# A change to a kernel

A Trainium2 kernel in raw Bass. Each change is traced through the code before it is run; then its result is given, and at the end why.

## The inputs

From the reference program:

~~~python
kernel_name = 'mk_early_fusion_embed_d1_tok_img256_r4_73974f'
~~~

The reference program's inputs, by name, type and shape:

~~~text
x: float32 [64, 64, 64, 3]
x_txt: int32 [64, 77]
L0_tok_fc0_w: float32 [3, 32]
L0_tok_fc0_b: float32 [32]
L0_tok_ln0_g: float32 [32]
L0_tok_ln0_b: float32 [32]
L0_tok_w1r: float32 [4, 32, 32, 12, 12]
L0_tok_w1i: float32 [4, 32, 32, 12, 12]
L0_tok_w2r: float32 [4, 32, 32, 12, 12]
L0_tok_w2i: float32 [4, 32, 32, 12, 12]
L0_tok_conv_w: float32 [4, 32, 32]
L0_tok_conv_b: float32 [4, 32]
L0_tok_ln_g: float32 [4, 32]
L0_tok_ln_b: float32 [4, 32]
L0_tok_fc1_w: float32 [32, 128]
L0_tok_fc1_b: float32 [128]
L0_tok_fc2_w: float32 [128, 64]
L0_tok_fc2_b: float32 [64]
L0_tok_fc3_w: float32 [64, 1]
L0_tok_fc3_b: float32 [1]
L0_txt_token_emb: float32 [8000, 64]
L0_txt_instr_emb: float32 [1024, 64]
L0_txt_arg_emb: float32 [1024, 64]
L0_txt_gamma: float32 [64]
L0_txt_beta: float32 [64]
L0_attn_W_qkv: float32 [192, 64]
L0_attn_W_proj: float32 [64, 64]
L0_attn_b_proj: float32 [64]
L0_attn_temperature: float32 [1]
L0_ffn_route_id: int32 [64]
L0_ffn_Wi: float32 [128, 64]
L0_ffn_bi: float32 [128]
L0_ffn_Wr: float32 [2, 16, 128, 128]
L0_ffn_br: float32 [2, 16, 128]
L0_ffn_Ws: float32 [2, 1, 128, 128]
L0_ffn_bs: float32 [2, 1, 128]
L0_ffn_Wo: float32 [64, 128]
L0_ffn_bo: float32 [64]
~~~

## The kernel

This version passes the check below. Parts that the changes do not touch are left out, as marked.

~~~python
import numpy as np
import concourse.bass as bass
from concourse import mybir
from contextlib import ExitStack, nullcontext
F32 = mybir.dt.float32
I32 = mybir.dt.int32
ALU = mybir.AluOpType
ACT = mybir.ActivationFunctionType
AX = mybir.AxisListType
IMGS, Y, X, C = 64, 64, 64, 32
PAIRS = IMGS // 2
KX, KYH = 12, 12
KY = 2 * KYH
MODES = KYH * KX
# ... lines 15 to 18 left out
TRIG = 2 * KX
# ... lines 20 to 23 left out
XCH = 4
WCH = MODES // COUPLES
ROWBUFS = 6
def at_least(eng, sem, value):
    if isinstance(value, int) and value <= 0:
        return
    eng.wait_ge(sem, value)
def waits_apart(eng, passed):
    eng.sem_inc(passed, 1)
# ... lines 33 to 43 left out
def behind(i, p, j, lag, per):
    n, j = divmod(per * p + j - lag, per)
    i, p = i + n // 2, n % 2
    if isinstance(i, int) and not 0 <= i < COUPLES:
        return None
    return i, p, j
def token_network(nc, t, tokens):
    with ExitStack() as ctx:
        def sb(name, shape, dt=F32):
            return ctx.enter_context(nc.sbuf_tensor(name, shape, dt))
        def sem(name):
            return ctx.enter_context(nc.semaphore(name))
        h_dram = nc.dram_tensor("h_scratch", [PAIRS, 128, 16 * 128], F32).ap()
        g_dram = nc.dram_tensor("g_scratch", [KY, 2, IMGS, 2, 6 * CH * 2], F32).ap()
        wsb = sb("wsb", [128, MODES, 2, C])
        xsb = sb("xsb", [128, MODES, IMGS])
# ... lines 60 to 72 left out
        sums, root, inv, step = ([sb(f"{n}{h}", [128, 2, 16]) for h in range(2)] for n in ("sums", "root", "inv", "step"))
        wmean = sb("wmean", [128, WCH, 2])
        gs = [flat[:, 768 * n:768 * n + 768].rearrange("p (g b s a c) -> p g b s a c", g=2, b=2, s=2, c=CH)
              for flat in (*(tile[:].rearrange("p u c v r -> p (u c v r)") for tile in hp), asb[1][:].rearrange("p x c s -> p (x c s)"))
              for n in range(2)]
        xin = [sb(f"xin{p}", [128, 2, 128]) for p in range(2)]
# ... lines 79 to 85 stand in the diff
        a2 = [sb(f"a2{k}", [128, 2, 512]) for k in range(2)]
        a2h = [a2, [sb(f"a2h{k}", [128, 2, 512]) for k in range(2)]]
        hst = [wsb[:, 16 * p:16 * p + 16].rearrange("p m s c -> p (m s c)") for p in range(2)]
        ident = sb("ident", [128, 128])
        d1 = sb("d1", [128, 2, 2 * KX, 2])
        cy = sb("cy", [128, KY])
# ... lines 92 to 101 left out
        wgram = sb("wgram", [128, 1 + XCH, C])
        wgm = sb("wgm", [128, 1 + XCH])
        gprod = sb("gprod", [128, XCH, C])
        gram = sb("gram", [128, XCH])
        pick = sb("pick", [128, XCH + 32])
        quad = sb("quad", [128, 2, XCH, 16])
        prod = [sb(f"prod{h}", [128, 2, XCH, 16]) for h in range(2)]
        f0x = sb("f0x", [128, 2, 4 * C])
        f0xm = sb("f0xm", [128, 4, 2])
        lnp = sb("lnp", [128, 2])
        stem_gb = sb("stem_gb", [128, 4])
# ... lines 113 to 131 left out
        rows1 = [(slice(0, C), by_row(a1[:].rearrange("p y n -> p (y n)"))), (slice(C, TH), a2_rows[0][:, 0:TH - C])]
        rows2 = [(slice(0, 9), a2_rows[0][:, 7:16]), (slice(9, 25), a2_rows[1]), (slice(25, TH), more)]
        ps = ctx.enter_context(nc.psum_tensor("ps", [128, 8, 512], F32))
        def is_last(s):
            return isinstance(s, int) and s == LAYERS
# ... lines 137 to 149 stand in the diff
        xin_ones = sem("xin_ones")
        small_step = sem("small_step")
        passed = sem("passed")
        zeroed = sem("zeroed")
        consts_ready = sem("consts_ready")
# ... lines 155 to 161 left out
        prod_ready = sem("prod_ready")
# ... lines 163 to 172 left out
        t_ready = sem("t_ready")
# ... lines 174 to 180 left out
        a_ready = sem("a_ready")
        x_psr = sem("x_psr")
        x_ready = sem("x_ready")
# ... lines 184 to 210 left out
        loads = [(wgram, t["fc0g"]), (pick, t["pick"]), (f0x, t["fc0x"]), (cb, t["conv_b"]), (cw, t["conv_w"]), (gbx, t["gbx"]), (lnp, t["lnp"]), (stem_gb, t["stem_gb"]),
# ... lines 212 to 220 left out
        def where(i, p, h, lag):
            c = behind(i, p, h, lag, 2)
# ... lines 223 to 227 left out
        def load_rows(eng, b, g, c):
            src = g_dram[:, c, bass.ds(2 * g, 2)].rearrange("k m b n -> k (m b n)")
            eng.dma_start(gin[64 * c:64 * c + KY].rearrange("k m s a c -> k (m s a c)"), src).then_inc(gt_in[b], 16)
            for n in range(2):
                eng.dma_start(gin[64 * c + 32:64 * c + 32 + KY, :, n].rearrange("k m a c -> k m (a c)"),
                              src.rearrange("k (m s n) -> k m s n", m=4, s=2)[:, :, 1 - n]).then_inc(gt_in[b], 16)
        def store_rows(eng, s, e, j):
            for b in range(2):
                eng.wait_ge(gs_ready[b], KY // 2 * (s - 1) + e + 1)
            waits_apart(eng, passed)
# ... lines 238 to 240 left out
        def all_stored(eng, s):
            for n in range(ROWBUFS):
                eng.wait_ge(g_out[n], 32 * (KY // 2 // ROWBUFS) * s)
            waits_apart(eng, passed)
        def z_part(tile, c, n):
            return tile[0:64 + 2 * TRIG].rearrange("k e (c n) -> k c e n", n=16)[:, c:c + n]
        def z_part_last(tile, c, n):
            return tile[0:64 + 2 * TRIG].rearrange("k e (v c r) -> k c (e v) r", v=2, r=8)[:, c:c + n]
# ... lines 249 to 251 left out
        def _(sp):
            for dst, src in loads:
                sp.dma_start(dst[:], src[:]).then_inc(const_in, 16)
# ... lines 255 to 259 left out
            def load_xp(i, p):
                sp.dma_start(xp[p][:, :, 0:XCH - 1].rearrange("p u k v r -> p u (k v r)"), t["xp"][bass.ds(2 * i + p, 1)]
# ... lines 262 to 266 left out
            for dst, src in late_loads:
                sp.dma_start(dst[:], src[:]).then_inc(late_in, 16)
            for dst, name in ((state[:], "state"), (pos, "pos"), (txt_gb[:], "txt_gb")):
                sp.dma_start(dst, t[name]).then_inc(txt_in, 16)
            sp.wait_ge(zeroed, 1)
            def load_w(s, i):
                if not (isinstance(i, int) and i == 0 and isinstance(s, int) and s == 0):
                    sp.wait_ge(w_cent, s * COUPLES + i)
                    waits_apart(sp, passed)
# ... lines 276 to 279 left out
            def store_h(s, g, h):
                sp.wait_ge(hc_ready, 4 * rank(s, g) + 2 * h + 2)
                waits_apart(sp, passed)
# ... lines 283 to 286 left out
            def stem_step(i, p, h):
                g = 2 * i + p
                if behind(i, p, h, 0, 2):
                    if p == 0 and h == 0:
                        load_w(0, i)
                    if h == 1 and (nxt := behind(i, p, 0, -4, 2)):
                        sp.wait_ge(main_ready, 2 * rank(0, g) + 2)
                        waits_apart(sp, passed)
                        load_x(nxt[0], nxt[1])
                if h == 0 and not (isinstance(i, int) and g == 0) and behind(i, p, h, 0, 2) and (nxt := behind(i, p, h, -2, 2)):
                    sp.wait_ge(norm_ready, 4 * g)
                    waits_apart(sp, passed)
# ... lines 299 to 305 left out
            def between(s, final):
                for h in range(2):
                    sp.wait_ge(h_out[h], 16 * PAIRS * s)
                waits_apart(sp, passed)
# ... lines 310 to 317 left out
                waits_apart(sp, passed)
                load_both(1 if final else 0, 1)
            def layer_pass(s):
                between(s, False)
                def step(i, p, h):
                    g = 2 * i + p
                    if p == 0 and h == 0 and behind(i, p, h, 0, 2):
                        load_w(s, i)
                    if nxt := where(i, p, h, -2):
                        sp.wait_ge(main_ready, 2 * rank(s, g) + h + 1)
                        waits_apart(sp, passed)
                        load_h(0, *nxt)
                    if h == 1 and behind(i, p, h, 0, 2) and (nxt := where(i, p, 0, -4)):
                        sp.wait_ge(gt_ready, rank(s, g) + 1 - PAIRS + 1)
                        waits_apart(sp, passed)
# ... lines 333 to 338 left out
            def last_pass(s):
                between(s, True)
                def step(i, p, h):
                    g = 2 * i + p
                    if behind(i, p, h, 0, 2) and (nxt := where(i, p, h, -4)):
                        if h == 0:
                            sp.wait_ge(gt_ready, rank(s, g) + 1 - PAIRS + 1)
                            waits_apart(sp, passed)
                            load_both(p, nxt[0])
                        sp.wait_ge(main_ready, 2 * rank(s, g) + h + 1)
                        waits_apart(sp, passed)
                        load_h(p, *nxt)
                    if h == 0 and (c := behind(i, p, 1, 4, 2)):
                        n = 2 * c[0] + c[1]
                        sp.wait_ge(hst_ready, 2 * n + 2)
                        waits_apart(sp, passed)
# ... lines 355 to 363 left out
                    if isinstance(i, int) and i == COUPLES - 1 and p == 0 and h == 0:
# ... lines 365 to 375 left out
        def _(pe):
            pe.wait_ge(const_in, NCONST)
            pe.wait_ge(consts_ready, CONSTS)
            def keep_awake(bank, columns, count):
                for _ in range(count):
                    if columns > 128:
                        moving = ident[:].unsqueeze(1).to_broadcast([128, columns // 128, 128])
                    else:
                        moving = ident[:, 0:columns]
# ... lines 385 to 391 stand in the diff
                                 ).then_inc(main_ready, 1)
            def widen(s, b, g, h):
                q = 2 * rank(s, g) + h
                pe.wait_ge(norm_ready, 2 * q if is_last(s) else 2 * q - 2)
                if h == 0:
# ... lines 397 to 401 left out
                for u in range(2):
                    k = slice(64 * u, 64 * u + 2 * TRIG)
                    nc.tensor.matmul(main_ps(s, h, u), ex[k], zb[b][k, h, :],
                                     start=True, stop=False, skip_group_check=True, tile_position=(64 * u, 0))
            def conv(s, b, g, h):
                if is_last(s):
                    pe.wait_ge(h_in[b][h], 16 * ((LAYERS - 1) * PAIRS * (1 - b) + (g - b) // 2 + 1) if isinstance(g, int)
# ... lines 409 to 411 left out
                if isinstance(g, int) and g == 0 and h == 0:
                    pe.wait_ge(cw_ready, s)
                waits_apart(pe, passed)
                for r in range(8):
                    for u in range(2):
                        for m in range(2):
                            k = slice(64 * u, 64 * u + 64)
                            last = nc.tensor.matmul(main_ps(s, h, u)[64 * m:64 * m + 64, r:512:8],
                                                    hc[b][k, 8 * h + r, 64 * m:64 * m + 64], cwl[k],
                                                    start=False, stop=True, skip_group_check=True,
                                                    tile_position=(64 * u, 64 * m))
                last.then_inc(main_ready, 1)
            def modes(z, b, k, col):
                for c in range(2):
                    for u in range(2):
                        rows = slice(64 * c, 64 * c + 64)
                        last = nc.tensor.matmul(z[c][64 * u:64 * u + 2 * TRIG, 32 * col:32 * col + 32],
                                                gt[b][rows, k].rearrange("k n s a -> k (n s a)"), dyi[rows, u, :],
                                                start=True, stop=True, tile_position=(64 * c, 64 * u))
                return last
            def i1(s, g, first, end):
                if first == 0:
                    pe.wait_ge(gt_ready, rank(s, g) - PAIRS + 1)
                    pe.wait_ge(x_ready, PAIRS * s if isinstance(g, int) and g < 3 else rank(s, g) - 2)
                    waits_apart(pe, passed)
# ... lines 437 to 440 left out
            def i1_last(b, g, h, e):
                if h == 0 and e == 0:
                    pe.wait_ge(gt_ready, rank(LAYERS, g) - PAIRS + 1)
                if isinstance(g, int):
                    at_least(pe, zl_ready, 8 * g + 4 * h + 2 * e)
                waits_apart(pe, passed)
# ... lines 447 to 449 left out
            def turn(s, b, g, h, k):
# ... lines 451 to 453 left out
                for a in range(4):
                    src = hp[b][:, :, :, :, 8 * h + 4 * k + a].rearrange("p u c v -> p (u c v)")
                    last = nc.tensor.transpose(t_mid[:, 128 * a:128 * a + 128], src, ident[:])
                last.then_inc(t_ready, 1)
            def turn_last(g, h, k):
# ... lines 459 to 461 left out
                for a in range(4):
                    src = zt[h][:].rearrange("p u (n r) -> p (u n) r", r=8)[:, :, 2 * a + k]
                    last = nc.tensor.transpose(t_last[:, 128 * a:128 * a + 128], src, ident[:])
                last.then_inc(t_ready, 1)
            def f1(s, b, g, j):
                if j == 0:
                    pe.wait_ge(hp_ready, 4 * rank(s, g) + 4)
                pe.wait_ge(a_ready, 4 * rank(s, g) + j)
                for k in range(8):
                    for a in range(2):
                        for u in range(2):
                            row = 64 * a + 32 * u
                            last = nc.tensor.matmul(a_ps[row:row + 32, 2 * TRIG * k:2 * TRIG * k + 2 * TRIG],
                                                    hp[b][:, u, 8 * j + k].rearrange("p v r -> p (v r)"),
                                                    d1[:, a].rearrange("p x s -> p (x s)"),
                                                    start=True, stop=True, tile_position=(0, row))
                last.then_inc(a_psr, 1)
            def f2(s, b, g, m):
                if m == 0:
                    pe.wait_ge(a_ready, 4 * rank(s, g) + 4)
                    at_least(pe, x_ready, rank(s, g))
                for a in range(6):
                    for c in range(2):
                        o = KY * (6 * m + a)
                        last = nc.tensor.matmul(x_ps[64 * c:64 * c + 64, o:o + KY],
                                                asb[b][:, KX * m + 2 * a + c].rearrange("y c s -> y (c s)"),
                                                cy[:], start=True, stop=True, tile_position=(0, 64 * c))
                if m == 1:
                    last.then_inc(x_psr, 1)
            def turn_x(b, g, h):
# ... lines 492 to 498 stand in the diff
                last.then_inc(hx_psr, 1)
# ... lines 500 to 509 stand in the diff
                for k in range(XCH):
                    for a in range(2):
                        for u in range(2):
                            row = 64 * a + 32 * u
                            last = nc.tensor.matmul(ax_ps[row:row + 32, 2 * TRIG * k:2 * TRIG * k + 2 * TRIG],
                                                    hx[b][:, u, k].rearrange("p v r -> p (v r)"),
                                                    d1[:, a].rearrange("p x s -> p (x s)"),
                                                    start=True, stop=True, tile_position=(0, row))
# ... lines 518 to 523 stand in the diff
                            row = 64 * m + 32 * c
                            last = nc.tensor.matmul(xk_ps[row:row + 2 * XCH, KY * a:KY * a + KY],
                                                    asx[:, KX * m + 2 * a + c].rearrange("y k s -> y (k s)"),
                                                    cy[:], start=True, stop=True, tile_position=(0, row))
                last.then_inc(xk_psr, 1)
# ... lines 529 to 534 stand in the diff
                last.then_inc(x_psr, 1)
            def stem():
# ... lines 537 to 546 stand in the diff
                        f1_x(c[1], 2 * c[0] + c[1])
                    if c := behind(i, p, h, 2, 2):
                        turn_x(c[1], 2 * c[0] + c[1], h)
                    if h == 0 and (c := where(i, p, h, 3)):
                        f2_x(c[0])
                    if h == 1 and (c := where(i, p, h, 4)):
# ... lines 553 to 555 left out
            def layer(s):
                def where_older(g):
                    return nullcontext() if isinstance(g, int) else pe.If(g >= 2)
                def where_next(g):
                    return nullcontext() if isinstance(g, int) else pe.If(g < PAIRS - 1)
                def step(g):
                    edge = isinstance(g, int)
# ... lines 563 to 571 left out
                    if drain:
                        keep_awake(z_mid[0], 256, 1)
# ... lines 574 to 578 left out
                    if drain:
                        keep_awake(z_mid[0], 256, 1)
                    if old:
                        turn(s, 0, g - 1, 0, 1)
                    if drain:
                        keep_awake(z_mid[0], 512, 1)
# ... lines 585 to 590 left out
                    for j, piece in enumerate(((0, 6), (6, 11), (11, 16))):
# ... lines 592 to 594 left out
                        if drain:
                            keep_awake(z_mid[0], 128, 2)
# ... lines 597 to 600 left out
                    if edge and g == 0:
                        keep_awake(ps[:, 7, :], 512, 3)
                    if edge and g == PAIRS + 1:
                        keep_awake(z_mid[0], 256, 1)
# ... lines 605 to 613 left out
            def mix(s):
                before = KY // 2 * (s - 1)
                pe.wait_ge(x_ready, PAIRS * s)
                pe.wait_ge(w_cent, COUPLES * s)
                pe.wait_ge(hc_ready, 4 * PAIRS * s)
                waits_apart(pe, passed)
                for e in range(KY // 2):
                    if e >= 4:
                        for b in range(2):
                            pe.wait_ge(gs_ready[b], before + e - 3)
                        waits_apart(pe, passed)
                    for a in range(6):
                        for j in range(2):
                            for b in range(2):
                                k, mode = slice(64 * b, 64 * b + 64), KY * a + 2 * e + j
                                last = nc.tensor.matmul(
                                    ps[64 * j:64 * j + 64, 2 * (e % 4) + b, 64 * a:64 * a + 64],
                                    xsb[k, mode, :], wsb[k, mode].rearrange("k s c -> k (s c)"),
                                    start=True, stop=True, tile_position=(64 * b, 64 * j))
                    last.then_inc(mix_ready, 1)
                pe.wait_ge(gs_ready[0], before + KY // 2 - 3)
                waits_apart(pe, passed)
                keep_awake(ps[:, 0, :], 512, 6)
                for b in range(2):
                    pe.wait_ge(gs_ready[b], KY // 2 * s)
                waits_apart(pe, passed)
            def fc1_rows(g, h, k):
# ... lines 641 to 644 left out
                for y in range(4):
                    rows = slice(32 * y, 32 * y + 32)
                    last = nc.tensor.matmul(f1_ps[:, y, :], fc1[rows],
                                            ho[h][rows, 4 * k:4 * k + 4, :].rearrange("c a n -> c (a n)"),
                                            start=True, stop=True, tile_position=(32 * y, 0))
                last.then_inc(f1_psr, 1)
            def batches_before(g, h, k):
                n = 8 * g + 4 * h + 2 * k + 16
                return min(n, 8 * PAIRS) if isinstance(n, int) else n
            def fc2_rows(g, h, k):
                n = 4 * g + 2 * h + k
                for u in range(2):
                    pe.wait_ge(a1_ready, 2 * n + u + 1)
                    for v in range(2):
                        last = nc.tensor.matmul(f2_ps[64 * v:64 * v + 64, u, :], fc2[:], a1[:, 2 * u + v, :],
                                                start=True, stop=True, tile_position=(0, 64 * v))
                last.then_inc(f2_psr, 1)
            def fc3_rows(g, h):
                pe.wait_ge(a2_ready, 4 * g + 2 * h + 2)
                at_least(pe, hst_ready, 2 * g + h)
                for k in range(2):
                    for u in range(2):
                        row = 32 * (2 * k + u)
                        last = nc.tensor.matmul(f3_ps[row:row + 32], fc3[:], a2h[h][k][:, u, :],
                                                start=True, stop=True, tile_position=(0, row))
# ... lines 670 to 672 left out
            def last_pass(s):
                def step(i, p, h):
                    g = 2 * i + p
                    heads, c, nxt = where(i, p, h, 2), where(i, p, h, 1), where(i, p, h, -2)
                    for k in range(2):
                        if heads:
                            fc1_rows(*heads, k)
                        if k == 0 and behind(i, p, h, 0, 2):
# ... lines 681 to 705 left out
        def _(act):
            act.wait_ge(const_in, NCONST)
            act.wait_ge(consts_ready, CONSTS)
            def square(s, g, h, u):
# ... lines 710 to 712 left out
                if is_last(s):
                    dst = sql[u][:, :, 0:C, :].rearrange("p v c r -> p v (c r)")
                else:
                    dst = sq[u][:, 0:C, :].rearrange("p (v c) n -> p v (c n)", v=2)
                nc.scalar.activation(dst, main_ps(s, h, u).rearrange("p (v n) -> p v n", v=2), ACT.Square
                                     ).then_inc(sq_ready, 1)
            def gelu(s, g, h, u):
                if u == 0 and h == 0:
                    act.wait_ge(a_psr, 4 * rank(s, g))
                if u == 0 and h == 1:
                    act.wait_ge(t_ready, 4 * rank(s, g))
                act.wait_ge(zt_ready, 4 * (rank(s, g) - PAIRS) + 2 * h + u + 1)
                nc.scalar.activation(hp_unit(0, h, u), zt[h][:, u].rearrange("p (n r) -> p n r", r=8), ACT.Gelu
                                     ).then_inc(hp_ready, 1)
            def hc_copy(s, g, h, k):
                if k == 0:
                    at_least(act, h_out[h], 16 * rank(s, g))
# ... lines 730 to 736 stand in the diff
            def stem_root(g, h):
                act.wait_ge(var_ready, 4 * g + 2 * h + 2)
                nc.scalar.activation(root[h][:], sums[h][:], ACT.Sqrt).then_inc(root_ready, 1)
            def affine(g, h, k):
                act.wait_ge(t_ready, 4 * rank(LAYERS, g) + 2 * h + k + 1)
                nc.scalar.activation(ho[h][:, 4 * k:4 * k + 4].rearrange("p a n -> p (a n)"), t_last, ACT.Identity,
                                     bias=lnp[:, 1:2], scale=lnp[:, 0:1]).then_inc(hc_ready, 1)
            def a_copy(s, b, g, j):
                act.wait_ge(a_psr, 4 * rank(s, g) + j + 1)
                nc.scalar.copy(asb[b][:, :, 8 * j:8 * j + 8, :].rearrange("p x g s -> p g x s"),
                               a_ps.rearrange("p (g x s) -> p g x s", g=8, s=2)).then_inc(a_ready, 1)
            def z_copy(s, g):
                act.wait_ge(z_psr, rank(s, g) - PAIRS + 1)
                nc.scalar.copy(z_part(zb[0], CH, CH), z_mid[1][0:64 + 2 * TRIG].rearrange("k (c e n) -> k c e n", c=CH, e=2)
                               ).then_inc(zb_ready[1], 1)
            def x_copy(s, g):
                act.wait_ge(x_psr, rank(s, g) + 1)
                dst = xsb[:, :, bass.ds(2 * g, 2)]
                if s is STEM:
                    nc.scalar.activation(dst, xs_ps.rearrange("p m k -> p k m"), ACT.Copy, scale=stem_gb[:, 2:3]).then_inc(x_ready, 1)
                else:
                    nc.scalar.copy(dst, x_ps.rearrange("p (m k) -> p k m", m=2)).then_inc(x_ready, 1)
            def coefficients(s, g, n):
                if n == 0:
                    act.wait_ge(gt_in[0], 96 * (rank(s, g) - PAIRS + 1))
                dst, src = gt[0][:, :, :, n, :], gin[:, :, n].rearrange("k m a c -> k c m a")
                if n == 0:
                    nc.scalar.copy(dst, src)
                else:
                    nc.scalar.activation(dst, src, ACT.Copy, scale=side[:]).then_inc(gt_ready, 1)
            def hx_copy(g, h):
                act.wait_ge(hx_psr, 2 * g + h + 1)
                at_least(act, t_ready, 4 * g + 2 * h - 2)
                nc.scalar.copy(hxT[h], hx_ps).then_inc(hx_ready, 1)
            def ax_copy(g):
                act.wait_ge(a_psr, g + 1)
                at_least(act, xk_psr, g)
                nc.scalar.copy(asx.rearrange("p x k s -> p k x s"), ax_ps.rearrange("p (k x s) -> p k x s", k=XCH, s=2)
                               ).then_inc(a_ready, 1)
            def xk_copy(g):
                act.wait_ge(xk_psr, g + 1)
                at_least(act, x_psr, g)
                nc.scalar.copy(xk, xk_ps).then_inc(xk_ready, 1)
            def stem():
                def step(i, p, h):
# ... lines 782 to 784 left out
                    if behind(i, p, h, 0, 2):
# ... lines 786 to 797 left out
                act.sem_inc(a_ready, 3 * PAIRS)
# ... lines 799 to 839 left out
            def mix(s):
                for e in range(KY // 2):
                    stored(act, s, e)
                    act.wait_ge(mix_ready, KY // 2 * (s - 1) + e + 1)
                    nc.scalar.copy(gs[e % ROWBUFS][:, :, 1], by_group(ps[:, 2 * (e % 4) + 1, 0:KX * C])).then_inc(gs_ready[1], 1)
# ... lines 845 to 852 left out
            def gelu1(g, h, k):
                act.wait_ge(f1_psr, 4 * g + 2 * h + k + 1)
                for u in range(2):
                    nc.scalar.activation(a1[:, 2 * u:2 * u + 2, :], f1_ps[:, 2 * u:2 * u + 2, :], ACT.Gelu, bias=fc1b[:]
                                         ).then_inc(a1_ready, 1)
            def gelu2(g, h, k):
                act.wait_ge(f2_psr, 4 * g + 2 * h + k + 1)
                at_least(act, f3_psr, 2 * g + h - 1)
                nc.scalar.activation(a2h[h][k][:], f2_ps, ACT.Gelu, bias=fc2b[:]).then_inc(a2_ready, 1)
            def last_pass(s):
                def step(i, p, h):
                    heads, c = where(i, p, h, 2), where(i, p, h, 1)
                    for k in range(2):
                        if heads:
                            gelu1(*heads, k)
                        if k == 0 and behind(i, p, h, 0, 2):
# ... lines 869 to 891 left out
        def _(dve):
            def text_rows():
# ... lines 894 to 911 left out
                for half in range(2):
                    k, r, w = TH * half, slice(64 * half, 64 * half + 64), TH if half == 0 else TXT - TH
                    for m, src in enumerate((state[r, k:k + w], add[b][r, PAD + k:PAD + k + w], args[r, k:k + w])):
                        v.tensor_copy(idx[r, m, 0:w], src).then_inc(idx_ready, 1)
# ... lines 916 to 950 left out
            small = [(cb[:], cbm[:], [64, LAYERS, C]),
                     (cw[:, 0:LAYERS - 1].rearrange("p l (c v) -> p l v c", v=2), cwm[:, 0:LAYERS - 1], [128, LAYERS - 1, 2, C]),
                     (cw[:, LAYERS - 1].rearrange("p (v c) -> p v c", v=2), cwm[:, LAYERS - 1], [128, 2, C]),
                     (wgram[:], wgm[:], [128, 1 + XCH, C]),
                     (f0x[:].rearrange("p w (a c b) -> p (w a) b c", a=2, b=2), f0xm[:], [128, 4, 2, C])]
# ... lines 956 to 964 left out
            nc.vector.tensor_tensor(gprod[:], wgram[:, 1:1 + XCH], wgram[:, 0:1].to_broadcast([128, XCH, C]), ALU.mult
# ... lines 966 to 969 left out
            nc.vector.tensor_tensor(gram[:], gram[:], pick[:, 32:32 + XCH], ALU.add).then_inc(small_step, 1)
            dve.wait_ge(small_step, steps + 3)
            wide = [128, 2, XCH, 16]
# ... lines 973 to 976 left out
            for p in range(2):
                nc.vector.memset(xp[p][:, :, XCH - 1], 1.0).then_inc(consts_ready, 1)
# ... lines 979 to 981 left out
            nc.vector.tensor_scalar(stem_gb[:, 3:4], stem_gb[:, 3:4], float(Y * X), None, ALU.mult).then_inc(consts_ready, 1)
            for gain in (gbx[:, :, 0, :], lnp[:, 0:1], stem_gb[:, 0:1], stem_gb[:, 2:3]):
                nc.vector.tensor_scalar(gain, gain, float(np.sqrt(C)), None, ALU.mult).then_inc(consts_ready, 1)
            nc.vector.memset(ps[:, 4:8, :], 0.0).then_inc(consts_ready, 1)
# ... lines 986 to 988 left out
            def reduce(s, g, h, u):
# ... lines 990 to 992 left out
                if is_last(s):
                    dst, src = var[u][:].rearrange("p (v r) -> p v r", v=2), sql[u][:].rearrange("p v c r -> p v r c")
                else:
                    dst, src = var[u][:], sq[u][:].rearrange("p c n -> p n c")
                nc.vector.tensor_reduce(dst, src, axis=AX.X, op=ALU.add).then_inc(var_ready, 1)
            def normalise(s, g, h, u):
                n = 4 * rank(s, g) + 2 * h + u
                dve.wait_ge(rstd_ready, n + 1)
                if is_last(s):
                    dve.wait_ge(t_ready, 2 * (2 * rank(s, g) + h) - 2)
                    by_px = lambda tile: tile.rearrange("p (v c r) -> p v c r", v=2, c=C)
                    scale = rstd[u][:].rearrange("p (v r) -> p v r", v=2).unsqueeze(2).to_broadcast([128, 2, C, 8])
                else:
                    at_least(dve, hp_ready, n - 3)
                    by_px = lambda tile: tile.rearrange("p (c n) -> p c n", c=C)
                    scale = rstd[u][:].unsqueeze(1).to_broadcast([128, C, 16])
                nc.vector.tensor_tensor(by_px(zt[h][:, u]), by_px(main_ps(s, h, u)), scale, ALU.mult).then_inc(norm_ready, 1)
            def by_input(tile, h):
                return tile.rearrange("p u k v r -> p u (k v) r")[:, :, :, 8 * h:8 * h + 8]
            def quad_form(i, p, h):
# ... lines 1013 to 1017 left out
                nc.vector.tensor_tensor(prod[h][:].rearrange("p u k (v r) -> p u (k v) r", v=2),
                                        quad_ps(h).rearrange("p (u k r) -> p u k r", u=2, r=8), by_input(xp[p], h), ALU.mult
                                        ).then_inc(prod_ready, 1)
                dve.wait_ge(prod_ready, q + 1)
# ... lines 1022 to 1037 left out
            def stem_normalise(i, p, h):
# ... lines 1039 to 1043 left out
                for u in range(2):
                    part = (slice(None), u, slice(None), slice(None), slice(8 * h, 8 * h + 8))
                    nc.vector.tensor_tensor(hx[p][part], xp[p][part],
                                            inv[h][:, u].rearrange("p (v r) -> p v r", v=2).unsqueeze(1)
                                            .to_broadcast([128, XCH, 2, 8]), ALU.mult).then_inc(norm_ready, 1)
# ... lines 1049 to 1055 left out
            def bias(s, g, h, u):
# ... lines 1057 to 1060 left out
            def z_copy(s, g):
                dve.wait_ge(z_psr, rank(s, g) - PAIRS + 1)
                nc.vector.tensor_copy(z_part(zb[0], 0, CH), z_mid[0][0:64 + 2 * TRIG].rearrange("k (c e n) -> k c e n", c=CH, e=2)
                                      ).then_inc(zb_ready[0], 1)
            def z_copy_last(b, g, h, e):
                dve.wait_ge(zl_psr, 4 * g + 2 * h + e + 1)
                for c in range(2):
                    nc.vector.tensor_copy(z_part_last(zb[b], CH * c + 8 * h + 4 * e, 4),
                                          z_last[c][0:64 + 2 * TRIG].rearrange("k (c n r) -> k c n r", c=4, r=8)
                                          ).then_inc(zl_ready, 1)
            def coefficients(b, g):
                dve.wait_ge(gt_in[b], 48 * (g - b) + 96 + 96 * (LAYERS - 1) * PAIRS * (1 - b))
                for n in range(2):
                    dst, src = gt[b][:, :, :, n, :], gin[:, :, n].rearrange("k m a c -> k c m a")
                    if n == 0:
                        nc.vector.tensor_copy(dst, src)
                    else:
                        nc.vector.tensor_scalar(dst, src, side[:], None, ALU.mult).then_inc(gt_ready, 1)
            def w_sum(s, i):
                dve.wait_ge(w_in, 16 * (COUPLES * s + i + 1))
                if not (isinstance(i, int) and i == 0 and s is STEM):
# ... lines 1082 to 1084 left out
            def stem():
                def step(i, p, h):
                    old = behind(i, p, h, 1, 2)
                    here = behind(i, p, h, 0, 2)
# ... lines 1089 to 1102 left out
            def layer(s):
                def even(i, p):
                    here, old = where(i, p, 0, 0), where(i, p, 0, 1)
                    if old:
                        normalise(s, *old, 0)
                        gain(s, *old, 0)
                        bias(s, *old, 0)
                    if here:
                        reduce(s, *here, 0)
                    if old:
                        normalise(s, *old, 1)
                        gain(s, *old, 1)
                        bias(s, *old, 1)
                    if here:
                        reduce(s, *here, 1)
                def odd(i, p):
                    here, old = where(i, p, 1, 0), where(i, p, 1, 1)
                    if old:
                        normalise(s, *old, 0)
                        gain(s, *old, 0)
                        bias(s, *old, 0)
# ... lines 1124 to 1133 left out
                    if old:
                        bias(s, *old, 1)
# ... lines 1136 to 1138 left out
            def last_pass(s):
                def step(i, p, h):
# ... lines 1141 to 1144 left out
                    if behind(i, p, h, 0, 2):
# ... lines 1146 to 1148 left out
                    if behind(i, p, h, 0, 2):
# ... lines 1150 to 1156 left out
                    if isinstance(i, int) and i == 1 and p == 0:
                        text_end(h)
                    if isinstance(i, int) and i == 1 and p == 1 and h == 0:
# ... lines 1160 to 1166 left out
            def mix(s):
                for e in range(KY // 2):
                    stored(dve, s, e)
                    dve.wait_ge(mix_ready, KY // 2 * (s - 1) + e + 1)
                    copy = nc.vector.tensor_copy(gs[e % ROWBUFS][:, :, 0], by_group(ps[:, 2 * (e % 4), 0:KX * C]))
# ... lines 1172 to 1179 left out
            dve.wait_ge(x_ready, PAIRS)
            nc.vector.tensor_scalar(xsb[:, 0, :], xsb[:, 0, :], stem_gb[:, 3:4], None, ALU.add).then_inc(dc_ready, 1)
# ... lines 1182 to 1197 left out
        def _(pool):
# ... lines 1199 to 1204 left out
            def w_centre(s, i):
                k = COUPLES * s + i
                chunk = wsb[:, bass.ds(i * WCH, WCH)]
                if s is STEM and isinstance(i, int) and i == 0:
                    pool.wait_ge(late_in, NLATE)
                pool.wait_ge(w_mean, k + 1)
                waits_apart(pool, passed)
# ... lines 1212 to 1216 left out
                waits_apart(pool, passed)
                nc.gpsimd.tensor_tensor(chunk[:, :, 0, :], chunk[:, :, 0, :], sgn[:].unsqueeze(2).to_broadcast([128, WCH, C]),
                                        ALU.mult).then_inc(w_cent, 1)
            def run_pass(s, final=False):
                def step(i, p, h):
                    if behind(i, p, h, 0, 2):
# ... lines 1223 to 1227 left out
            def stem():
                paced = 4 * (COUPLES - 2)
                for i in range(COUPLES):
                    for j in range(4):
# ... lines 1232 to 1240 left out
                        waits_apart(pool, passed)
                        gather(first, end - first)
            def gather(first, count):
                for k, c in [divmod(n, TH) for n in range(first, first + count)]:
                    dst = emb[:, c, :] if k == 0 else [tile[:, c - at.start, :] for at, tile in (rows1, rows2)[k - 1]
                                                       if at.start <= c < at.stop][0]
                    nc.gpsimd.indirect_dma_start(
                        out=dst, out_offset=None, in_=t[("token_emb", "instr_emb", "arg_emb")[k]],
# ... lines 1249 to 1263 left out
def attention_and_experts(nc, t, tokens, out):
    with ExitStack() as ctx:
        def sb(name, shape, dt=F32):
            return ctx.enter_context(nc.sbuf_tensor(name, shape, dt))
        def sem(name):
            return ctx.enter_context(nc.semaphore(name))
# ... lines 1270 to 1316 left out
        ps = ctx.enter_context(nc.psum_tensor("pst", [128, 8, 512], F32))
        s_ps = ps[:, 0:2, 0:4 * KEYS]
        p_ps = ps[0:KEYS, 2:4, :]
        o_ps = ps[:, 4, 0:3 * HEADS * (HD + 1)]
        fr_ps = [ps[:, 5, :], ps[:, 6, :]]
        ff_ps = ps[:, 7, :]
# ... lines 1323 to 1374 left out
        def at(i, p, b, lag):
            return behind(i, p, b, lag, 3)
# ... lines 1377 to 1379 left out
        def _(sp):
            for dst, name in loads:
                sp.dma_start(dst[:], t[name]).then_inc(t_const, 16)
            sp.wait_ge(xs_zero, 2)
            def load(dst, i, p, done):
                for m in range(2):
                    sp.dma_start(dst[64 * m:64 * m + BLK], tokens[bass.ds(2 * num(i, p) + m, 1)]
# ... lines 1387 to 1389 left out
            for dst, name in expert_loads:
                sp.dma_start(dst[:], t[name]).then_inc(t_experts, 16)
            sp.wait_ge(t_setup, 4)
            def step(i, p, b):
                if b == 0 and at(i, p, 0, 0):
                    if not (isinstance(i, int) and i == 0):
                        sp.wait_ge(h1_ready, num(i, p) - 1)
                        waits_apart(sp, t_passed)
                    load(xr[p], i, p, xr_in[p])
                if b == 0 and at(i, p, 0, 0) and (c := at(i, p, 0, -6)):
                    sp.wait_ge(xn_ready, num(i, p) + 1)
                    waits_apart(sp, t_passed)
                    load(xs[p], c[0], c[1], xs_in[p])
                if b == 0 and (c := at(i, p, 0, 9)):
                    sp.wait_ge(fin_ready, num(c[0], c[1]) + 1)
                    waits_apart(sp, t_passed)
# ... lines 1406 to 1412 left out
        def _(pe):
# ... lines 1414 to 1416 left out
            def front1(i, p):
# ... lines 1418 to 1420 left out
                waits_apart(pe, t_passed)
# ... lines 1422 to 1438 left out
            def scores(i, p, b):
# ... lines 1440 to 1444 left out
                waits_apart(pe, t_passed)
                for h in range(2):
                    for m in range(2):
                        rows = slice(64 * h, 64 * h + 64)
                        last = nc.tensor.matmul(s_ps[64 * m:64 * m + 64, h, :], qT[p][rows, m, BLK * b:BLK * b + 64],
                                                km[p][rows, m, :, KEY0[b]:KEY0[b] + KEYS],
                                                start=True, stop=True, tile_position=(64 * h, 64 * m))
# ... lines 1452 to 1473 left out
            def back_o(i, p):
                g = num(i, p)
                pe.wait_ge(osb_ready, g + 1)
                pe.wait_ge(q_ready, min(g + 3, PAIRS) if isinstance(g, int) else g + 3)
                waits_apart(pe, t_passed)
# ... lines 1479 to 1486 left out
            def back_y(i, p):
# ... lines 1488 to 1490 left out
                waits_apart(pe, t_passed)
# ... lines 1492 to 1549 left out
        def _(act):
# ... lines 1551 to 1586 left out
            def relu_in(i, p):
                act.wait_ge(f_psr, 3 * num(i, p) + 1)
                nc.scalar.activation(ff[0][:].rearrange("k b m n -> k (b m n)"), ff_ps[:, 0:384], ACT.Relu, bias=bi[:]
                                     ).then_inc(f_ready, 1)
            def relu_layer(i, p, l):
                act.wait_ge(f_psr, 3 * num(i, p) + l + 2)
                for m in range(2):
                    last = nc.scalar.activation(ff[l + 1][:, :, m, :], ff_ps[:, 192 * m:192 * m + 192]
                                                .rearrange("k (b n) -> k b n", b=3), ACT.Relu, bias=wc[p][:, l, m, HID:HID + 1])
# ... lines 1596 to 1741 left out
        def _(pool):
            pool.wait_ge(t_setup, 6)
            def power(va, rs, va_ready, rs_ready, i, p):
                g = num(i, p)
                pool.wait_ge(va_ready, g + 1)
                waits_apart(pool, t_passed)
# ... lines 1748 to 1788 left out
def layouts(inp):
# ... lines 1790 to 1799 left out
    out["w"] = w.reshape(LAYERS, 128, MODES, 2, C)
    cw = np.zeros((2, C, 2, LAYERS, C, 2), np.float32)
    fc0g = np.zeros((2, 64, 1 + XCH, C), np.float32)
    pick = np.zeros((2, 64, XCH + 32), np.float32)
# ... lines 1804 to 1811 left out
    pick[:, 48, 32 + XCH - 1] = C * EPS
# ... lines 1813 to 1815 left out
    f4 = np.concatenate([f("L0_tok_fc0_w"), f("L0_tok_fc0_b")[None]])
    fc0g[:, :, 1:] = f4
    out["fc0g"] = fc0g.reshape(128, 1 + XCH, C)
    out["pick"] = pick.reshape(128, XCH + 32)
    f0x = np.zeros((128, 2, 2, C, 2), np.float32)
    for k in range(XCH):
# ... lines 1822 to 1828 stand in the diff
    g = np.concatenate([f("L0_tok_ln0_g")[None], f("L0_tok_ln_g")])
    b = np.concatenate([f("L0_tok_ln0_b")[None], f("L0_tok_ln_b")])
    out["lnp"] = np.tile(np.stack([g[-1], b[-1]], axis=-1), (4, 1))
    sg, sb_ = g[0], b[0]
    zero = np.zeros(64)
    out["stem_gb"] = np.stack([np.tile(np.repeat(sg, 2), 2), np.tile(np.repeat(sb_, 2), 2), np.tile(np.repeat(sg, 2), 2),
# ... lines 1835 to 1884 left out
    out["d1"] = d1.reshape(128, 2, TRIG, 2)
    ex = ex.reshape(2, KX // 2, 2, 2, 128).transpose(0, 2, 3, 1, 4).reshape(2 * TRIG, 128)
# ... lines 1887 to 1908 left out
~~~

## The check

Each version is built for the chip and then run in the instruction-level simulator with its race detector on. The run must end, and the outputs must be finite and agree with the reference within bounds. A version can fail by a data race, a semaphore race, a deadlock, NaN or inf, wrong values, a read of memory that it has not written, or a refusal by the build. The simulator fills memory that was never written with NaN and refuses most reads of bytes that still belong to an earlier tile.

## Change 1, to the kernel above

~~~diff
--- before.py
+++ after.py
@@ -79,7 +79,7 @@
         spare = [tile[:].rearrange("p u c v r -> p (u c v r)") for tile in hp]
         by_pixel = lambda n: spare[1][:, 256 * n:256 * n + 256].rearrange("p (u k v r) -> p u k v r", u=2, k=XCH, v=2)
         xp, hx = [by_pixel(p) for p in range(2)], [by_pixel(2 + p) for p in range(2)]
-        hxT = [spare[1][0:48, 1024 + 512 * h:1536 + 512 * h] for h in range(2)]
+        hxT = [spare[1][0:112, 1024 + 256 * h:1280 + 256 * h] for h in range(2)]
         asx = spare[0][:, 0:2 * KX * XCH * 2].rearrange("p (x k s) -> p x k s", k=XCH, s=2)
         xk = spare[0][:, 512:512 + MODES]
         a1 = sb("a1", [128, 4, 512])
@@ -137,13 +137,16 @@
         def main_ps(s, h, u):
             return ps[:, u if is_last(s) else 2 * h + u, :]
         def quad_ps(h):
-            return ps[:, h, 0:128]
+            return ps[:, 0, 128 * h:128 * h + 128]
+        def channel_ps(q):
+            return ps[:, (1, 2, 3, 5)[q], 0:256]
         t_mid, t_last = ps[:, 4, :], ps[:, 2, :]
         z_mid, z_last = [ps[:, 5 + c, :] for c in range(2)], [ps[:, 6 + c, 0:128] for c in range(2)]
         x_ps = ps[:, 6, 0:2 * MODES]
         a_ps = ps[:, 7, 0:8 * TRIG * 2]
-        hx_ps, ax_ps, xk_ps = ps[0:48, 4, :], ps[:, 7, 0:XCH * TRIG * 2], ps[:, 7, 256:256 + MODES]
-        xs_ps = ps[:, 5:7, 0:MODES]
+        hx_ps = ps[0:112, 4, 0:256]
+        xs_ps = ps[:, 6:8, 0:MODES]
+        ax_ps, xk_ps = ps[:, 7, MODES:MODES + XCH * TRIG * 2], ps[:, 7, 512 - MODES:512]
         f1_ps, f2_ps, f3_ps = ps[:, 4:8, :], ps[:, 4:6, :], ps[:, 3, :]
         const_in = sem("const_in")
         late_in = sem("late_in")
@@ -385,7 +388,7 @@
                     nc.tensor.matmul(bank[:, 0:columns], ident[:], moving, start=True, stop=True)
             def widen_stem(p, i, h):
                 q = 2 * (2 * i + p) + h
-                at_least(pe, prod_ready, q - 1)
+                at_least(pe, prod_ready, q)
                 if h == 0:
                     pe.wait_ge(xin_in[p], 32 * (i + 1))
                 nc.tensor.matmul(quad_ps(h), xin[p][:, h, :], quad[:].rearrange("k u a n -> k (u a n)"), start=True, stop=True
@@ -492,7 +495,7 @@
                 pe.wait_ge(norm_ready, 4 * g + 2 * h + 2)
                 at_least(pe, hx_ready, 2 * g + h)
                 for r in range(8):
-                    q, a = divmod(r, 4)
+                    q, a = divmod(r, 2)
                     last = nc.tensor.matmul(hx_ps[32 * q:32 * q + 16, 128 * a:128 * a + 128],
                                             hx[b].rearrange("p u k v r -> p (u k v) r")[:, :, 8 * h + r], ident[:],
                                             start=True, stop=True, tile_position=(0, 32 * q))
@@ -500,10 +503,11 @@
             def channels_out(g, h):
                 pe.wait_ge(hx_ready, 2 * g + h + 1)
                 at_least(pe, hc_ready, 4 * g + 2 * h)
-                for q in range(2):
+                for q in range(4):
                     k = slice(32 * q, 32 * q + 16)
-                    nc.tensor.matmul(ps[:, 2 + q, :], f0x[k, 0, :], hxT[h][k], start=True, stop=True, tile_position=(32 * q, 0)
-                                     ).then_inc(t_ready, 1)
+                    last = nc.tensor.matmul(channel_ps(q), f0x[k, 0, :], hxT[h][k], start=True, stop=True, tile_position=(32 * q, 0))
+                    if q % 2:
+                        last.then_inc(t_ready, 1)
             def f1_x(b, g):
                 pe.wait_ge(norm_ready, 4 * g + 4)
                 at_least(pe, xk_ready, g)
@@ -518,6 +522,7 @@
                 last.then_inc(a_psr, 1)
             def f2_x(g):
                 pe.wait_ge(a_ready, g + 1)
+                at_least(pe, x_ready, g - 1)
                 for a in range(6):
                     for m in range(2):
                         for c in range(2):
@@ -529,6 +534,7 @@
             def modes_out(g):
                 pe.wait_ge(xk_ready, g + 1)
                 at_least(pe, x_ready, g)
+                pe.wait_ge(a_ready, min(g + 2, PAIRS) if isinstance(g, int) else g + 2)
                 for m in range(2):
                     k = slice(64 * m, 64 * m + 32 + 2 * XCH)
                     last = nc.tensor.matmul(xs_ps[:, m, :], f0x[k, 1, :], xk[k], start=True, stop=True, tile_position=(64 * m, 0))
@@ -537,10 +543,6 @@
                 def step(i, p, h):
                     if behind(i, p, h, 0, 2):
                         widen_stem(p, i, h)
-                    if p == 1 and h == 1 and behind(i, p, h, 0, 2):
-                        at_least(pe, x_ready, 2 * i - 1)
-                        waits_apart(pe, passed)
-                        keep_awake(xs_ps[:, 0, :], 112, 3)
                     if c := where(i, p, h, 3):
                         channels_out(*c)
                     if h == 1 and (c := behind(i, p, h, 2, 2)):
@@ -730,7 +732,8 @@
                 act.wait_ge(t_ready, 4 * rank(s, g) + 2 * h + k + 1)
                 dst = ho[h][:, 4 * k:4 * k + 4].rearrange("p a n -> p (a n)")
                 if s is STEM:
-                    nc.scalar.activation(dst, ps[:, 2 + k, :], ACT.Identity, bias=stem_gb[:, 1:2], scale=stem_gb[:, 0:1]
+                    src = ps[:, 1:3, 0:256] if k == 0 else ps[:, 3:6:2, 0:256]
+                    nc.scalar.activation(dst.rearrange("p (q n) -> p q n", q=2), src, ACT.Identity, bias=stem_gb[:, 1:2], scale=stem_gb[:, 0:1]
                                          ).then_inc(hc_ready, 1)
                 else:
                     nc.scalar.copy(dst, t_mid).then_inc(hc_ready, 1)
@@ -1822,7 +1825,7 @@
         for a in range(2):
             for b in range(2):
                 for n in range(2):
-                    f0x[32 * n + 8 * a + 2 * k + b, 0, a, :, b] = f4[k]
+                    f0x[[32 * n + 8 * a + 2 * k + b, 64 + 32 * n + 8 * a + 2 * k + b], 0, a, :, b] = f4[k]
                     f0x[64 * n + 32 * a + 2 * k + b, 1, a, :, b] = f4[k]
     out["fc0x"] = f0x.reshape(128, 2, 4 * C)
     out["conv_b"] = np.tile(f("L0_tok_conv_b")[None], (64, 1, 1))
~~~

### Trace

1. The hunks in order.
- hxT goes from 48 rows by 512 columns to 112 rows by 256 columns of spare[1].
- PSUM map: quad_ps moves to bank 0, columns 128h. New channel_ps uses banks 1, 2, 3, 5. hx_ps becomes 112 rows, 256 columns of bank 4. xs_ps moves from banks 5:7 to 6:8. ax_ps becomes bank 7 columns 144:336, xk_ps bank 7 columns 368:512.
- widen_stem waits for prod_ready q instead of q-1.
- turn_x uses divmod(r, 2), so q runs 0..3.
- channels_out runs four matmuls and increments t_ready after q=1 and q=3.
- f2_x gains at_least(pe, x_ready, g - 1).
- modes_out gains a wait on a_ready for min(g+2, PAIRS).
- The stem's keep_awake goes, with its wait on x_ready 2i-1.
- hc_copy reads two banks per k. f0x is filled at rows 64 and 96 too.

2. Does the quad share of bank 0 collide? The DVE product reads quad_ps(h), increments prod_ready once, and waits for prod_ready q+1 afterwards. widen_stem for q=1 waits for 1, the product of q=0; for q=2 it waits for 2. No PE write to bank 0 overlaps a product's read. quad_form(q-1) needs main_ready q, which the previous step's widening gives, so the tighter count asks for nothing later. `at_least(pe, prod_ready, q)` closes it.

3. turn_x and hx_copy. r=0..7 gives q=r//2 and a=r%2; rows 32q..32q+15, columns 128a. The last piece, r=7, is rows 96:112, columns 128:256, inside hx_ps. Output start partitions 0, 32, 64, 96 match tile_position (0,32q). The copy also reads rows 16:32 and the like; bank 4 was zeroed by `nc.vector.memset(ps[:, 4:8, :], 0.0)`, and PE and ACT both wait for consts_ready. hxT ends at column 1536, formerly 2048. Space is fine.

4. channels_out. K rows 32q..32q+16 for q=0..3, with tile_position (32q,0). Each row tile has its own bank, so the PSUM warning about different row tiles in one bank is respected. 256 fp32 columns fit a bank. f0x rows: n=0 gives 0 and 64, n=1 gives 32 and 96, so all four blocks hold f4. The NumPy index mixes a list with scalars and yields shape (2, C), to which f4[k] broadcasts. The row mean over 128 partitions covers the new rows.

5. hc_copy. t_ready reaches 2m+1 after q=1: banks 1 and 2 are full. It reaches 2m+2 after q=3: banks 3 and 5, and `ps[:, 3:6:2, 0:256]` names exactly those. Pixel order r=2q+a lands at column 128r of dst, as r=4q+a did. PE writes banks 3 and 5 while ACT reads 1 and 2, which is safe. The next channels_out waits for hc_ready 2m+2, so both copies are over. Bank 5 was an xs_ps bank; now nothing else in the stem uses it. mix(1) waits for hc_ready 4*PAIRS before overwriting the banks.

6. Bank 7 now carries three things: ax_ps, xk_ps and half of xs_ps. In half-steps n, f1_x(g) is at n=2g+3, f2_x(g) at 2g+4, modes_out(g) at 2g+5. Within a step the printed order is widening, channels_out, f1_x, turn_x, f2_x, modes_out.

7. modes_out(g) against ACT reads. At n=2g+5, f1_x(g+1) has been issued just before it, so ax_copy(g+1) may be reading bank 7. The new wait for a_ready g+2 holds modes_out back; at g=31 the min gives 32, the last count. xk_copy(g) is covered by xk_ready g+1, x_copy(g-1) by x_ready g. No cycle appears as long as ACT issues ax_copy(g+1) before x_copy(g); that order is in left-out lines.

8. f2_x(g) against x_copy(g-1). x_copy reads xs_ps, banks 6 and 7, after x_psr g, which modes_out(g-1) posts at n=2g+3. f2_x(g) writes bank 7 at n=2g+4. With g=5: modes_out(4) runs at n=13 and posts x_psr 5; x_copy(4) then reads bank 7 columns 0:144 and posts x_ready 5. f2_x(5) at n=14 waits for x_ready 4, which is x_copy(3) only. Moreover modes_out(4) itself already waited for x_ready 4 on the same in-order queue, so the new wait adds nothing. The copy the write must follow needs count g, not g-1.

9. Do other waits between n=13 and the write order it? Widening 14 needs prod_ready 14. channels_out(11) needs hx_ready 12 and hc_ready 22. turn_x(12) needs norm_ready 26 and hx_ready 12. f2_x(5) needs a_ready 6, and modes_out(4) already needed that. hx_copy(11) and hc_copy(10) both depend on PE work issued before modes_out(4). None names x_copy(4). norm_ready 26 depends on ACT's stem_root for q=12, which could stand after x_copy(4) on ACT; the ACT stem loop is left out, so that chain cannot be confirmed.

10. If ACT instead issues xk_copy(5) before x_copy(4), f2_x(5) is safe, but f1_x(6) at n=15 writes bank 7 with only norm_ready 28 and xk_ready 6 awaited. xk_copy(5) would then be finished and x_copy(4) might still be reading. So either ACT order leaves one bank 7 write without an explicit wait. The PSUM page treats a PE write and a ScalarE read in one bank and quadrant as a collision even at disjoint columns; the old map kept xs_ps in banks 5 and 6, away from these writes.

11. The first trips are mild: f2_x(0) has no earlier x_copy. f2_x(1) with x_copy(0) is the first exposed pair: at_least(x_ready, 0) returns without a wait.

12. The removed keep_awake wait ordered x_copy(g-3) only for xs_ps; modes_out's own x_ready wait covers that. Its loss opens nothing further.

13. Weighing: shapes, values and the other banks hold together. The fault met first would be PE writing xk_ps in bank 7 while ScalarE still reads xs_ps there, from g=1 on. Only an unseen ACT order feeding norm_ready, hx_ready or hc_ready could hide it. A data race is the forecast, with real doubt because of the left-out ACT loop.

Verdict before the run: it fails with a data race (chance of passing: 36 in 100).

### Result

The version failed with a data race.

~~~text
PsumBankConflict: PSUM bank conflict (core 0): PE WRITE(ps) and the earlier Activation READ(ps) both use PSUM bank 7, partitions 0-31, and nothing orders them: the earlier instruction is Activation instruction #20 and engine PE is only synchronized with Activation instructions through #19.
Prior Instruction I-5676 : ACT Activation wait:S[x_psr]>=1 out=[dt.float32@xsb_set:[[9216, 128], [64, 144], [1, 2]]] in=[dt.float32@ps_set+3072:[[4096, 128], [1, 144], [512, 2]], 0, dt.float32@stem_gb_set+2:[[4, 128], [1, 1]], 0] func=ActivationFunctionType.Copy  update:S[x_ready]++1
Current Instruction I-1366 :  PE Matmult wait:S[a_ready]>=2 out=[dt.float32@ps_set+3952:[[4096, 8], [1, 24]]] in=[dt.float32@cy_set:[[24, 128], [1, 24]], dt.float32@hp0_set:[[2048, 128], [1, 8]]] start_tensor_calc=True stop_tensor_calc=True tile_size=(128, 32) tile_position=(0, 0) 
~~~

## Trying a fix

Steps 8 and 11 found this. The PE write at 3952 is `xk_ps` column 368, `f2_x(1)`; Activation #20, waiting for `x_psr` 1, is `x_copy(0)`. `at_least(pe, x_ready, g - 1)` asks for nothing at g=1. It must ask for count g.

~~~diff
--- before.py
+++ after.py
@@ -523,5 +523,5 @@
             def f2_x(g):
                 pe.wait_ge(a_ready, g + 1)
-                at_least(pe, x_ready, g - 1)
+                at_least(pe, x_ready, g)
                 for a in range(6):
                     for m in range(2):
~~~

Count g means `x_copy(g-1)` has left bank 7 before `f2_x(g)` writes. The next `f1_x(g+1)` follows on the same queue, so step 10's exposure closes too. `modes_out(g-1)` is issued earlier, and the run had `x_copy(0)` executed before `f2_x(1)`, which argues against a cycle. The risks left are another Activation order in later trips and a conflict the first one hid in left-out code. Chance of passing: 84 in 100.

The patched version passed the check.

The conflict is gone and the rest of the check passes; the patched version was not run on a chip. The patch cures the fault: `f2_x(g)` now follows `x_copy(g-1)`, and so does `f1_x(g+1)`, which comes later on the same queue, so no other printed line needs mending. It gives up the overlap of `f2_x(g)` with `x_copy(g-1)` and keeps the rest of the change. No run tests the other hunks alone.

## Why change 1 failed

The deciding rule is the one on the Trainium skill's page "PSUM — Partial Sum Buffer", and the check enforces it: two engines that access one bank × quadrant at the same time collide, disjoint columns included. Before the change `xs_ps` was `ps[:, 5:7, 0:MODES]`, which kept ScalarE's read of it out of bank 7. On a chip an overlap raises `PSUM_COLLISION` and can give the reader wrong data (not run).

The trace in hindsight. The forecast was right. Steps 8 and 11 decided it, and both hold. Steps 7, 9 and 10 left ACT's stem order open, being in left-out lines; the failing run settles that no such chain orders `x_copy(0)` before `f2_x(1)`. Step 10's further case, `f1_x(6)` against `x_copy(4)`, needs ACT to issue `xk_copy(5)` before `x_copy(4)`. The patched version, with the same ACT order, rules that out: its `f2_x(5)` waits for `x_ready` 5 and `xk_copy(5)` waits for `f2_x(5)`, so that order would deadlock.

To carry over. When a PSUM region is moved into a bank that another engine's traffic already uses, list every access to that bank and check that a wait, or a chain of waits and queue order, orders it against each other engine's accesses to the same bank × quadrant, even at disjoint columns. Evaluate an added `at_least` at the first trips, where a count of 0 is no wait.
